# A change to a kernel

A Trainium2 kernel in raw Bass. Each change is traced through the code before it is run; then its result is given, and at the end why.

## The inputs

From the reference program:

~~~python
kernel_name = 'mk_gnn_resnorm_d2_gnn_r8_02ce21'
~~~

The reference program's inputs, by name, type and shape:

~~~text
x: float32 [12500, 160]
src: int32 [200000]
dst: int32 [200000]
edge_attr_3: float32 [200000, 3]
edge_attr_4: float32 [200000, 4]
edge_attr_64: float32 [200000, 64]
node_vec1: float32 [12500, 1]
L0_gnn_Wm_ss: float32 [64, 64]
L0_gnn_Wm_vv: float32 [32, 64]
L0_gnn_Wm_sv: float32 [64, 32]
L0_gnn_Wm_vs: float32 [32, 32]
L0_gnn_Lm_s: float32 [64, 64]
L0_gnn_Lm_v: float32 [32, 32]
L0_gnn_Wu_ss: float32 [64, 64, 64]
L0_gnn_Wu_vv: float32 [32, 32, 64]
L0_gnn_Wu_sv: float32 [64, 32, 32]
L0_gnn_Wu_vs: float32 [32, 64, 32]
L0_gnn_Lu_s: float32 [64, 64]
L0_gnn_Lu_v: float32 [32, 32]
L1_gnn_ln1_w0: float32 [64]
L1_gnn_ln1_b0: float32 [64]
L1_gnn_ln1_w1: float32 [32]
L1_gnn_ln2_w0: float32 [64]
L1_gnn_ln2_b0: float32 [64]
L1_gnn_ln2_w1: float32 [32]
L1_gnn_msrc_ws: float32 [64, 64]
L1_gnn_msrc_wv: float32 [32, 32]
L1_gnn_mdst_ws: float32 [64, 64]
L1_gnn_mdst_bs: float32 [64]
L1_gnn_mdst_wv: float32 [32, 32]
L1_gnn_rw1: float32 [64, 64]
L1_gnn_rb1: float32 [64]
L1_gnn_rg1: float32 [64]
L1_gnn_rbe1: float32 [64]
L1_gnn_rw2: float32 [64, 64]
L1_gnn_rb2: float32 [64]
L1_gnn_rg2: float32 [64]
L1_gnn_rbe2: float32 [64]
L1_gnn_rw3: float32 [64, 224]
L1_gnn_roff: float32 [224]
L1_gnn_lin_ws: float32 [96, 128]
L1_gnn_lin_bs: float32 [128]
L1_gnn_lin_wv: float32 [128, 32]
L1_gnn_alpha_dot: float32 [8, 8]
L1_gnn_proj_ws: float32 [64, 64]
L1_gnn_proj_bs: float32 [64]
L1_gnn_proj_wv: float32 [32, 32]
L1_gnn_f1_ws: float32 [64, 192]
L1_gnn_f1_bs: float32 [192]
L1_gnn_f1_wv: float32 [32, 64]
L1_gnn_f2_ws: float32 [128, 64]
L1_gnn_f2_bs: float32 [64]
L1_gnn_f2_wv: float32 [64, 32]
~~~

## The kernel

This version passes the check below. Parts that the changes do not touch are left out, as marked.

~~~python
from contextlib import ExitStack
import numpy as np
import concourse.bass as bass
from concourse import mybir
from concourse.alu_op_type import AluOpType as ALU
F32 = mybir.dt.float32
I32 = mybir.dt.int32
BF16 = mybir.dt.bfloat16
ACT = mybir.ActivationFunctionType
AX = mybir.AxisListType
REAL_N, REAL_E = 12500, 200000
R = 128
NT, ET = 100, 1568
N, E = NT * R, ET * R
GT = 4
S, V = 64, 32
# ... lines 17 to 24 left out
HEADS = 8
# ... lines 26 to 61 left out
    def sb(self, name, shape, dt=F32):
        return self.ctx.enter_context(self.nc.sbuf_tensor(name, shape, dt))
# ... lines 64 to 70 left out
def bc(ap, count, at):
    shape = list(ap.shape)
    return ap.unsqueeze(at).broadcast_to(shape[:at] + [count] + shape[at:])
def gate(eng, k):
    eng.wait_ge(k["ready"], 4)
# ... lines 76 to 110 left out
def edge_ranks(nc, m, k, ps, dstI, before, lower, LR, baseI, BASE):
    own = ExitStack()
    NB = -(-ET // 128)
    with own:
# ... lines 115 to 120 left out
        here, vec, counted, kept, out_s = (mm.sem("er_" + n) for n in ("here", "vec", "counted", "kept", "out"))
# ... lines 122 to 178 left out
def node_ranks(nc, m, k, ps, P, lower, nodes, T0, TD):
    own = ExitStack()
    with own:
        mm = Mem(nc, own)
        low = mm.sb("nr_low", [128, 128])
        within, cols, upto, some = (mm.sb("nr_" + n, [128, NT]) for n in ("within", "cols", "upto", "some"))
# ... lines 185 to 218 left out
SB = ET // GT
STEPS = 8
PASSES = SB // STEPS
class At:
    def __init__(self, t, r):
        self.t, self.r = t, r
    def n(self, per, plus=0, back=0):
        return self.t * (STEPS * per) + ((self.r - back) * per + plus)
    def before(self, i):
        return isinstance(self.t, int) and self.t * STEPS + self.r < i
    def groups(self, plus=0):
        return self.t * (STEPS // 4) + (self.r // 4 + plus)
    def uses(self, per, plus=0):
        return self.t * per + plus
    def plus(self, d):
        return At(self.t + (self.r + d) // STEPS, (self.r + d) % STEPS)
    def within(self):
        return not isinstance(self.t, int) or self.t < PASSES
# ... lines 237 to 241 left out
def layer0_edges(nc, m, k, ps, W, T0, index, rows_src, LR, baseI, iota, attr, sums, es, H):
    own = ExitStack()
    UW = MSG0 + 2
    with own:
        mm = Mem(nc, own)
        sb, sem = mm.sb, mm.sem
# ... lines 248 to 262 left out
        ranked, picked, spread, measured, multiplied, u_ready, q_ready, summed, total_ready = (sem("e0_" + n) for n in (
# ... lines 264 to 273 left out
        with nc.Block() as block:
# ... lines 275 to 359 left out
            def _(dve):
                def messages(i):
# ... lines 362 to 370 left out
                    if not i.before(1):
                        gate(dve, k)
                        dve.wait_ge(u_ready, i.n(1, 1, 1))
                    to = u[:, p]
# ... lines 375 to 380 left out
                    if i.r % 4 == 2:
                        gate(dve, k)
                        dve.wait_ge(scaled_here, i.uses(2, i.r // 4 + 1))
                    dve.tensor_tensor(to[:, :, V:MSG0], far[:], g[:, :, X:2 * X], ALU.add).then_inc(multiplied, 1)
# ... lines 385 to 388 left out
                    dve.tensor_reduce(to[:, :, 0:V], prod[:].rearrange("n c i u -> n c u i"), AX.X,
                                      ALU.add).then_inc(u_ready, 1)
                def selections(i):
                    p, s, gp = i.r % 2, i.r % 4, i.r // 4
                    gate(dve, k)
                    dve.wait_ge(local_here[gp], i.uses(16, 16))
# ... lines 395 to 399 left out
                def equals(i):
                    p, s, gp = i.r % 2, i.r % 4, i.r // 4
                    gate(dve, k)
                    dve.wait_ge(row_here[gp], i.uses(16, 16))
                    gate(dve, k)
                    dve.wait_ge(at_here[gp], i.uses(16, 16))
# ... lines 406 to 408 left out
                    dve.tensor_tensor(q[:, p], row[:, gp, GT * R * s:GT * R * s + GT * R].rearrange("r (c e) -> r c e", c=GT),
                                      bc(at[:, gp, 4 * s:4 * s + 4], R, 2), ALU.is_equal).then_inc(q_ready, 1)
# ... lines 411 to 466 left out
            def _(pe):
                def spread_out(i):
                    p, s = i.r % 2, i.r % 4
                    gate(pe, k)
                    pe.wait_ge(picked, i.n(1, 1))
                    gate(pe, k)
                    pe.wait_ge(win_here[s], i.uses(256, 128 * (i.r // 4) + 128))
                    if not i.before(1):
                        gate(pe, k)
                        pe.wait_ge(multiplied, i.n(1))
                    for c in range(GT):
                        pe.matmul(g[:, c, :], pick[:, p, R * c:R * c + R], win[:, s, c, :], start=True, stop=True
                                  ).then_inc(spread, 1)
                def add_equal(i):
                    p = i.r % 2
                    gate(pe, k)
                    pe.wait_ge(u_ready, i.n(1, 1))
# ... lines 484 to 506 left out
            def _(act):
# ... lines 508 to 516 left out
                def evacuate(i):
# ... lines 518 to 520 left out
                    if not i.before(4):
                        gate(act, k)
                        act.wait_ge(placed, i.n(1, 1, 4))
                        for c in range(GT):
                            gate(act, k)
                            act.wait_ge(added[p][c], i.uses(64, 16 * (i.r // 2) - 16))
                    act.activation(total[:, i.r % 4], out, ACT.Copy).then_inc(total_ready, 1)
# ... lines 528 to 547 left out
class Radial:
    def __init__(self, m, k, ps, W, es, H):
        self.k, self.W, self.H, self.es = k, W, H, es
# ... lines 551 to 556 left out
        self.cleared, self.upped, self.squared, self.varied, self.logged, self.rooted, self.scaled, self.silued = (
            m.sem("r_" + n) for n in ("cleared", "upped", "squared", "varied", "logged", "rooted", "scaled", "silued"))
# ... lines 559 to 565 left out
    def store(self, sp, t, less):
        gate(sp, self.k)
        sp.wait_ge(self.silued, t * 4 + (8 + less))
# ... lines 569 to 574 left out
    def hidden(self, pe, i, p, lay):
# ... lines 576 to 578 left out
        if lay == 0:
            gate(pe, self.k)
            pe.wait_ge(self.here[p], i.uses(32, 16 * (i.r // 4) + 16))
        elif not i.before(4):
            gate(pe, self.k)
            pe.wait_ge(self.silued, i.groups() * 4)
# ... lines 585 to 613 left out
    def normalise(self, dve, i, slot):
        gate(dve, self.k)
        dve.wait_ge(self.rooted, i.n(1, 1))
        if not i.before(8):
            gate(dve, self.k)
            dve.wait_ge(self.silued, i.groups(-1) * 4)
# ... lines 620 to 622 left out
    def silu(self, act, i, slots):
# ... lines 624 to 626 left out
        for slot in slots:
# ... lines 628 to 632 left out
            act.activation((self.h, self.h2)[lay][:, p, :], y[:, slot, :], ACT.Silu,
                           bias=self.W["rb"][:, b + 2:b + 3], scale=self.W["rb"][:, b + 1:b + 2]).then_inc(self.silued, 1)
def layer0_tables(nc, m, k, ps, x, xT, W, rank, T0):
# ... lines 636 to 638 left out
    with own:
# ... lines 640 to 644 left out
        with nc.Block() as block:
# ... lines 646 to 670 left out
            def _(act):
                for q in range(NT // 2):
# ... lines 673 to 677 left out
                    act.activation(out[:, b, j:j + 2, 0:320].rearrange("n c (a w) -> n c a w", a=2)[:, :, :, 0:S],
                                   of[:, :, 0:128].rearrange("n c (a w) -> n c a w", a=2), ACT.Copy).then_inc(kept_s, 1)
                    act.activation(out[:, b, j:j + 2, 320:352], of[:, :, 128:160], ACT.Copy).then_inc(kept_s, 1)
# ... lines 681 to 723 left out
class Loads:
    def __init__(self, m, name):
        self.loaded, self.zeroed, self.tiles, self.loads = m.sem(name + "_loaded"), m.sem(name + "_zeroed"), [], []
    def add(self, loads, also=()):
# ... lines 728 to 734 left out
    def begin(self, sp):
        sp.wait_ge(self.zeroed, len(self.tiles))
        for _, to, of in self.loads:
            sp.dma_start(to, of).then_inc(self.loaded, 16)
# ... lines 739 to 753 left out
class Group:
    def __init__(self, turn, p):
        self.turn, self.p = turn, p
    def n(self, per, plus=0, back=0):
        return self.turn * (2 * per) + ((self.p - back) * per + plus)
    def uses(self, per):
        return self.turn * per + per
    def before(self, i):
        return isinstance(self.turn, int) and 2 * self.turn + self.p < i
    def plus(self, d):
        return Group(self.turn + (self.p + d) // 2, (self.p + d) % 2)
    def within(self):
        return not isinstance(self.turn, int) or self.before(NG)
# ... lines 767 to 774 left out
def node_update0(nc, m, k, ps, W, xT, xG, sums, X1, TS, TD, rank):
    own = ExitStack()
    with own:
        mm = Mem(nc, own)
        sb, sem = mm.sb, mm.sem
# ... lines 780 to 795 left out
        summed, turned, ag_kept, a0_up, a0_kept, copied, a1_up, a1_kept, ones_set = (sem("n1_" + n) for n in (
# ... lines 797 to 805 left out
        add = dict(op0=ALU.mult, op1=ALU.add)
        with nc.Block() as block:
            @block.sync
            def _(sp):
# ... lines 810 to 851 left out
                def store_x(c):
                    gate(sp, k)
                    sp.wait_ge(normed1, c.n(2, 2))
                    to = X1[bass.ds(c.n(1), 1)].rearrange("g x n -> (g x) n")
                    sp.dma_start(to[0:S], x1s[:]).then_inc(x_stored, 16)
                    sp.dma_start(to[S:X], x1v[:]).then_inc(x_stored, 16)
# ... lines 858 to 941 left out
            def _(dve):
                def scalars(g, s):
# ... lines 944 to 948 left out
                    dve.tensor_tensor(z[:, s % 4], z[:, s % 4], bc(ps[:, A1, :], 4, 1), ALU.mult).then_inc(z_ready, 1)
                def mixed(g, s):
                    to = p1[:, s % 2]
                    if s == 0:
# ... lines 953 to 955 left out
                        dve.wait_ge(x_here[g.p], g.uses(96))
# ... lines 957 to 961 left out
                    dve.tensor_tensor(to, bc(ps[:, G1, :], 3, 1), ast[:, g.p], ALU.mult).then_inc(weighed, 1)
# ... lines 963 to 967 left out
                    dve.tensor_tensor(p2[:], bc(ps[:, G2, :], 3, 1), xst[:, g.p], ALU.mult).then_inc(weighed, 1)
# ... lines 969 to 1029 left out
            def _(pe):
                I = k["ident"]
                def turn(g):
                    gate(pe, k)
                    pe.wait_ge(summed, g.n(3, 3))
                    if not g.before(1):
                        gate(pe, k)
                        pe.wait_ge(a1_kept, g.n(3))
                    for j in range(4):
                        e = slice(R * j, R * j + R)
                        last = pe.transpose(ps[0:V3, A0, e], a[:, j, 0:V3], I[:])
                    last.then_inc(turned, 1)
# ... lines 1042 to 1058 left out
                def maps(g, s):
                    if s == 0:
                        gate(pe, k)
                        pe.wait_ge(x_here[g.p], g.uses(96))
# ... lines 1063 to 1099 left out
                def total(bank, s_rows, v_rows, done):
                    ones = k["ones"]
                    pe.matmul(ps[0:V3, bank, :], ones[0:S, 0:V3], s_rows, start=True, stop=False)
                    pe.matmul(ps[0:V3, bank, :], ones[0:V3, 0:V3], v_rows, start=False, stop=True).then_inc(done, 1)
# ... lines 1104 to 1181 left out
            def _(act):
                eps = W["eps"]
                def keep_turned(g):
                    gate(act, k)
                    act.wait_ge(turned, g.n(1, 1))
# ... lines 1187 to 1189 left out
                    act.activation(agT[:], ps[0:V3, A0, :], ACT.Copy).then_inc(ag_kept, 1)
                def keep0(g):
# ... lines 1192 to 1198 left out
                    act.activation(a0[:, g.p, :], ps[:, A1, :], ACT.Copy).then_inc(a0_kept, 1)
                def copy4(g, i):
# ... lines 1201 to 1206 left out
                    act.activation(four[:].rearrange("n (j r v) -> n j r v", j=4, r=4),
                                   bc(a[:, :, V3 + V * i:V3 + V * i + V], 4, 2), ACT.Copy).then_inc(copied, 1)
                def keep1(g, i):
# ... lines 1210 to 1216 left out
                    act.activation(ast[:, g.p, i, :], ps[:, A0, :], ACT.Copy).then_inc(a1_kept, 1)
                def keep_u(c):
# ... lines 1219 to 1223 left out
                    act.activation(ys[:], ps[0:S, U0, :], ACT.Copy).then_inc(u0_kept, 1)
# ... lines 1225 to 1229 left out
                    act.activation(yv[:], ps[0:V3, U1, :], ACT.Copy).then_inc(u1_kept, 1)
# ... lines 1231 to 1279 left out
                def keep_rows(c, r):
# ... lines 1281 to 1287 left out
                    act.activation(rows[:, r], ps[:, C0:C0 + 2, 0:2 * X], ACT.Copy).then_inc(rows_kept, 1)
                def body(g):
# ... lines 1290 to 1314 left out
                    if b.within():
# ... lines 1316 to 1335 left out
    W = dict(s=m.sb("w_s", [S, 160]), v=m.sb("w_v", [V3, 192]))
# ... lines 1337 to 1344 left out
        W[n] = m.sb("w_" + n, shape)
# ... lines 1346 to 1366 left out
def prepare1(nc, mm, k, W):
    rsv, rvs = W["raw_sv"], W["raw_vs"]
    scale_all(nc, mm, k, "w0", [(W["s"][:], INV8), (W["v"][:], INV_SQRT32)])
    turned = mm.sem("w1_permuted")
    with nc.Block() as block:
        @block.vector
        def _(dve):
            dve.memset(W["eps"][:], EPS).then_inc(turned, 1)
            dve.tensor_copy(W["usv"][:].rearrange("u (w v) -> u w v", v=V),
                            rsv[:].rearrange("u v w -> u w v")).then_inc(turned, 1)
            dve.tensor_copy(W["uvs"][:].rearrange("v (w u) -> v w u", u=V),
                            rvs[:].rearrange("v u w -> v w u")).then_inc(turned, 1)
            dve.wait_ge(turned, 3)
# ... lines 1380 to 1384 left out
    with nc.Block() as block:
        @block.vector
        def _(dve):
            I = k["ident"]
            for r in (V, 2 * V):
                dve.tensor_copy(W["stack"][r:r + V, :].rearrange("u (a v) -> u a v", a=2)[:, :, r - V:r],
                                bc(I[r:r + V, r:r + V], 2, 1)).then_inc(twice, 1)
            for n, r in (("lus", S), ("luv", V3)):
                dve.scalar_tensor_tensor(out=W[n][:], in0=I[0:r, 0:r], scalar=2.0, in1=W[n][:], op0=ALU.mult, op1=ALU.add
                                         ).then_inc(twice, 1)
            dve.wait_ge(twice, 4)
def weights2(m, w, W, loading):
    for n, shape in dict(r1=[128, 128], r2=[128, 128], avg=[128, 128], rb=[128, 8], r3=[128, 224], la=[128, 2, HEADS, 8],
                         lb=[128, HEADS, 16], lc=[128, HEADS, 16], ad=[128, S]).items():
        W[n] = m.sb("w_" + n, shape)
# ... lines 1400 to 1405 left out
    loads += [(W["r3"], W["r3"][0:S, :], w["rw3"]), (W["r3"], W["r3"][S:S + 1, :], row_of(w["roff"], 224)),
              (W["la"], W["la"][0:S + V + 1, 0], w["lin_by_head"][:, :, 0:8]), (W["la"], W["la"][0:S + V + 1, 1], w["lin_by_head"][:, :, 8:16]),
              (W["ad"], W["ad"][:], w["alpha_dot"].rearrange("(a h) k -> a (h k)", a=1).broadcast_to([128, S]))]
    vectors = w["lin_wv"].rearrange("u (h j) -> u h j", h=HEADS)
    loads += [(W["lb"], W["lb"][0:S, :, 12:16], vectors[0:S]), (W["lb"], W["lb"][S:128, :, 0:4], vectors[S:128]),
              (W["lc"], W["lc"][0:S, :, 4:8], vectors[S:128]), (W["lc"], W["lc"][S:128, :, 8:12], vectors[S:128])]
    W["mean"] = m.sb("w2_mean", [128, 8])
    loading.add(loads, [W["avg"]])
def prepare2(nc, m, k, ps, W):
    scale_all(nc, m, k, "w2", [(W["lb"][0:S], SQ3), (W["lb"][S + V:128], SQ3 / SQ2), (W["lc"][V:2 * V], SQ3 / SQ2),
                               (W["lc"][S + V:128], SQ3 / SQ2)])
    done, turned = m.sem("w2_done"), m.sem("w2_turned")
    mean = W["mean"]
    with nc.Block() as block:
        @block.vector
        def _(dve):
# ... lines 1422 to 1436 left out
            step(dve.tensor_scalar(W["ad"][:], W["ad"][:], 0.4, None, ALU.mult))
            dve.wait_ge(turned, 1)
            step(dve.tensor_tensor(W["rb"][:, 0:6:3], W["rb"][:, 0:6:3], ps[:, 0, 0:6:3], ALU.subtract))
        @block.tensor
        def _(pe):
            pe.wait_ge(done, 2)
            pe.matmul(ps[:, 0, 0:6], W["avg"][:], W["rb"][:, 0:6], start=True, stop=True).then_inc(turned, 1)
            pe.wait_ge(turned, 1)
# ... lines 1445 to 1473 left out
SEG = 21
ROW = HEADS * SEG
KEPT = ROW + HEADS
def layer1_edges(nc, m, k, ps, W, TS, TD, index, LR, BASE, iota, dstI, rows_dst, heads_dst, H, yx, TOT):
    own = ExitStack()
    with own:
        mm = Mem(nc, own)
        sb, sem = mm.sb, mm.sem
# ... lines 1482 to 1486 left out
        hh = sb("e1_h", [128, 2, GT * R])
        m_ = sb("e1_m", [R, 4, GT, X])
        prod, cA, cB, cr = (sb("e1_" + n, [R, GT, 3, V]) for n in ("prod", "cA", "cB", "cr"))
# ... lines 1490 to 1496 stand in the diff
        mask, fwd, top = sb("e1_mask", [128, R + 1]), sb("e1_fwd", [128, R]), sb("e1_top", [128, R])
        q = sb("e1_q", [R, 2, GT, R])
        tot = sb("e1_tot", [R, 2, 16, KEPT])
# ... lines 1500 to 1505 left out
        blank, picked, spread, far_kept, q_ready = (sem("e1_" + n) for n in ("blank", "picked", "spread", "far_kept", "q_ready"))
        stored = [sem(f"e1_stored{s}") for s in range(STEPS)]
        ones_set, crossed, mixed, w_ready, d_ready, turned, kept, mapped, outs, by_y, freed = (sem("e1_" + n) for n in (
            "ones_set", "crossed", "mixed", "w_ready", "d_ready", "turned", "kept", "mapped", "outs", "by_y", "freed"))
        silued, logit, xT, apart, masked, forward, scanned, mT, shifted = (sem("e1_" + n) for n in (
            "silued", "logit", "xT", "apart", "masked", "forward", "scanned", "mT", "shifted"))
# ... lines 1512 to 1525 stand in the diff
            return val[:, gp].rearrange("r c (h x) -> r (c h) x", x=SEG)[:, :, 0]
        begun = sem("e1_begun")
        with nc.Block() as block:
            @block.sync
            def _(sp):
# ... lines 1531 to 1539 left out
                def load_windows(i):
                    s = i.r % 4
                    if s == 0:
                        sp.sem_inc(asked, 1)
                        gate(sp, k)
                        sp.wait_ge(base_here[i.r // 4], i.uses(16, 16))
# ... lines 1546 to 1566 left out
                def store(i, back):
                    j = i.r - back
                    slot = j % STEPS
                    sp.wait_ge(mkept, i.uses(2, j // 4 + 1))
                    sp.sem_inc(asked, 1)
                    gate(sp, k)
                    sp.wait_ge(totkept, i.n(2, 2, back))
                    sp.dma_start(TOT[bass.ds(i.n(1, 0, back), 1)].rearrange("g c r x -> (g r) c x"),
                                 tot[:, slot // 4, 4 * (slot % 4):4 * (slot % 4) + 4, :]).then_inc(stored[slot], 16)
                def body(t):
                    final = isinstance(t, int) and t == PASSES - 1
                    for r in range(STEPS):
                        i, ahead = At(t, r), At(t, r).plus(4)
                        if ahead.within():
# ... lines 1581 to 1619 left out
                passes(sp, body)
                for r in range(6):
                    store(At(PASSES, r), 6)
                for s in range(STEPS):
# ... lines 1624 to 1637 stand in the diff
                        if r % 4 == 0:
                            gate(pool, k)
                            pool.wait_ge(at_here[gp], i.uses(16, 16))
                        for c in range(GT):
                            if c % 2 == 0:
                                gate(pool, k)
                                pool.wait_ge(far_kept, i.n(2, c // 2 + 1))
                                pool.sem_inc(begun, 1)
                                gate(pool, k)
# ... lines 1647 to 1657 stand in the diff
                    p, s, gp = i.r % 2, i.r % 4, i.r // 4
                    gate(dve, k)
                    dve.wait_ge(local_here[gp], i.uses(16, 16))
                    if not i.before(2):
# ... lines 1662 to 1665 left out
                def sums(i):
                    s = i.r % 4
                    gate(dve, k)
                    dve.wait_ge(rows_here[s], i.uses(128, 64 * (i.r // 4) + 64))
                    vec = m_[:, s, :, S:X].rearrange("n c (i u) -> n c i u", i=3)
                    y = [bc(yx[:, j:j + 3, bass.ds(i.n(4), GT)].rearrange("n i c -> n c i"), V, 3) for j in range(3)]
# ... lines 1672 to 1679 left out
                    dve.tensor_tensor(cr[:], cA[:], cB[:], ALU.subtract).then_inc(mixed, 1)
                def weigh(i):
                    p, s = i.r % 2, i.r % 4
                    gate(dve, k)
# ... lines 1684 to 1690 stand in the diff
                                      bc(m_[:, s, :, 0:S], 2, 2), ALU.mult)
                    dve.tensor_tensor(to[:, :, :, 0], bc(w4[:, :, 128:160], 3, 2), vec, ALU.mult)
                    gate(dve, k)
                    dve.wait_ge(mixed, i.n(1, 1))
                    dve.tensor_tensor(to[:, :, :, 1], bc(w4[:, :, 192:224], 3, 2), cr[:], ALU.mult)
                    dve.tensor_tensor(d[:, p, :, 0, S:S + V], w4[:, :, 160:192], dot[:], ALU.mult).then_inc(d_ready, 1)
                def members(i):
                    j = i.r - 5
                    slot, gp = j % STEPS, j % STEPS // 4
                    cols = slice(4 * (slot % 4), 4 * (slot % 4) + 4)
                    gate(dve, k)
                    dve.wait_ge(row_here[gp], i.uses(16, 16 * (j // STEPS) + 16))
                    if not i.before(7):
                        gate(dve, k)
                        dve.wait_ge(summed, i.n(2, 2, 7))
                    dve.tensor_tensor(q[:, j % 2], row[:, gp, R * cols.start:R * cols.stop].rearrange(
                        "r (c e) -> r c e", c=GT), bc(dstI[:, 0, bass.ds(i.n(4, 0, 5), GT)], R, 2), ALU.is_equal
                                      ).then_inc(q_ready, 1)
# ... lines 1709 to 1733 stand in the diff
                    dve.wait_ge(dh_here[gp], i.uses(16, 16 * (i.r // 4)))
                    dve.tensor_tensor(mask[:, 1:R], dh[:, gp, 1:R], dh[:, gp, 0:R - 1], ALU.not_equal).then_inc(apart, 1)
                    gate(dve, k)
                    dve.wait_ge(apart, i.groups(0))
# ... lines 1738 to 1751 left out
                def shift(i):
                    gate(dve, k)
                    dve.wait_ge(mT, i.groups(0))
                    to = logits(1 - i.r // 4)
                    dve.tensor_tensor(to, to, ps[0:R, 7, 128:256], ALU.subtract).then_inc(shifted, 1)
                def body(t):
# ... lines 1758 to 1763 stand in the diff
                            scans(i)
                        if i.plus(4).within():
                            selections(i.plus(4))
                        if not i.before(1):
                            results(i.plus(-1))
# ... lines 1769 to 1784 left out
                sums(At(0, 0))
                weigh(At(0, 0))
                passes(dve, body)
                results(At(PASSES - 1, STEPS - 1))
                scans(At(PASSES, 0))
# ... lines 1790 to 1795 stand in the diff
                def weights(i):
                    p = i.r % 2
                    gate(pe, k)
                    pe.wait_ge(h_here[p], i.uses(64, 16 * (i.r // 2) + 16))
# ... lines 1800 to 1805 left out
                def spread_out(i, half, to, after):
                    p, s = i.r % 2, i.r % 4
                    if half == 0:
                        gate(pe, k)
                        pe.wait_ge(picked, i.n(1, 1))
                        gate(pe, k)
                        pe.wait_ge(win_here[s], i.uses(256, 128 * (i.r // 4) + 128))
                    if after is not None:
                        gate(pe, k)
                        pe.wait_ge(*after)
                    for c in (2 * half, 2 * half + 1):
                        last = pe.matmul(to[:, c % 2], pick[:, p, R * c:R * c + R], win[:, s, c, :], start=True, stop=True)
                    last.then_inc(spread, 1)
                def turn(i, j):
                    p = i.r % 2
                    gate(pe, k)
# ... lines 1822 to 1828 stand in the diff
                def totals(i, half):
                    j = i.r - 6
                    slot = j % STEPS
                    gate(pe, k)
                    pe.wait_ge(u_ready, i.n(1, 1, 6))
                    gate(pe, k)
                    pe.wait_ge(q_ready, i.n(1, 1, 6))
                    if not (i.before(7) and half == 0):
                        gate(pe, k)
                        pe.wait_ge(totkept, i.n(2, half, 6))
                    for c in (2 * half, 2 * half + 1):
                        last = pe.matmul(tot2[:, c % 2], q[:, j % 2, c, :], val[:, slot // 4, 4 * (slot % 4) + c, :],
                                         start=True, stop=True)
# ... lines 1842 to 1864 stand in the diff
                    pe.wait_ge(logit, i.n(1))
                    if not i.before(8):
                        gate(pe, k)
                        pe.wait_ge(mkept, i.groups(-1))
                    pe.transpose(ps[:, 7, 0:R], logits(1 - i.r // 4), I[:]).then_inc(xT, 1)
                def tops_down(i):
                    gate(pe, k)
                    pe.wait_ge(scanned, i.groups(0))
                    pe.transpose(ps[0:R, 7, 128:256], top[:], I[:]).then_inc(mT, 1)
                def body(t):
# ... lines 1875 to 1902 stand in the diff
                for r in range(3):
                    for half in range(2):
# ... lines 1905 to 1912 stand in the diff
                    for half in range(2):
                        totals(At(PASSES, r), half)
            @block.scalar
            def _(act):
                def weigh_up(i):
                    gp = 1 - i.r // 4
                    gate(act, k)
                    act.wait_ge(shifted, i.groups(0))
                    act.activation(logits(gp), logits(gp), ACT.Exp).then_inc(exped, 1)
                    if not i.before(13):
                        for s in range(4):
                            gate(act, k)
                            act.wait_ge(stored[4 * gp + s], i.uses(16, 16 * (i.r // 4) - 16))
                    act.activation(tot[:, gp, :, ROW:KEPT], ps[0:R, 7, 128:256].rearrange("r (c h) -> r c h", h=HEADS),
                                   ACT.Copy).then_inc(mkept, 1)
                def keep_far(i, half, of):
                    gate(act, k)
                    act.wait_ge(spread, i.n(2, half + 1))
                    if half == 0 and not i.before(4):
                        gate(act, k)
                        act.wait_ge(d_ready, i.n(1, 1, 4))
# ... lines 1934 to 1945 stand in the diff
                    gate(act, k)
                    act.wait_ge(summed, i.n(2, half + 1, 6))
                    if not i.before(14):
                        gate(act, k)
                        act.wait_ge(stored[slot], i.uses(16, 16 * (j // STEPS)))
                    at0 = 4 * (slot % 4) + 2 * half
                    act.activation(tot[:, slot // 4, at0:at0 + 2, 0:ROW], tot2, ACT.Copy).then_inc(totkept, 1)
# ... lines 1953 to 1959 stand in the diff
                    act.activation(silu[:, p], alpha4, ACT.Tanh, scale=0.5).then_inc(outs, 1)
                    if not here.before(8):
                        gate(act, k)
                        act.wait_ge(summed, here.n(2, 2, 8))
                    act.activation(values(i)[:, :, :, 1:9], scalars4, ACT.Copy).then_inc(outs, 1)
                def body(t):
                    for r in range(STEPS):
                        i = At(t, r)
# ... lines 1968 to 1992 stand in the diff
                        keep_totals(At(PASSES, r), half)
def node_places(nc, m, k, first, steps, lanes, lower, runs, nodes, P, ps, sums, cleared, loading):
    own = ExitStack()
    KC = 25
    NB = -(-ET // 128)
    with own:
# ... lines 1999 to 2011 left out
        with nc.Block() as block:
            @block.sync
            def _(sp):
                for to, of in ((firstI, first), (at, steps), (lane, lanes), (low, lower)):
                    sp.dma_start(to[:], of).then_inc(here, 16)
# ... lines 2017 to 2034 left out
            def _(dve):
# ... lines 2036 to 2045 left out
                step(dve.tensor_tensor(reached[:], bc(first_f[:], NT + 1, 2), bc(at[:], NB, 1), ALU.is_ge))
# ... lines 2047 to 2053 left out
                step(dve.tensor_tensor(by_lane[:], bc(first_f[:], 128, 2), bc(lane[:], NB, 1), ALU.is_equal))
# ... lines 2055 to 2070 left out
                for c in range(0, NT, KC):
# ... lines 2072 to 2074 left out
                    for j, (op, to) in enumerate(((ALU.is_le, upto), (ALU.is_equal, same))):
                        settled()
                        step(dve.tensor_tensor(flags[:, j, 0:wide], dst_rows[:, of, 1:R + 1], bc(nodes[:, of], R, 2), op))
                        settled()
                        step(dve.tensor_reduce(to[:, of], flags[:, j, 0:wide], AX.X, ALU.add))
# ... lines 2080 to 2089 left out
                step(dve.tensor_copy(P["last"][:], upto[:]))
                step(dve.tensor_copy(P["before"][:], tile_f[:]))
# ... lines 2092 to 2099 left out
def carry(nc, m, k, ps, ends, spread, TOT, CTAB, loading):
    own = ExitStack()
    NB = -(-ET // 128)
    HI = ROW - 128
    with own:
        mm = Mem(nc, own)
        sb = mm.sb
        rows = sb("cy_rows", [128, NB, KEPT])
        to = [sb("cy_t0", [128, ET]), sb("cy_t1", [HI, ET]), sb("cy_top", [HEADS, ET])]
        e3 = sb("cy_ends", [HEADS, 3, ET], I32)
        pen, run, old, alpha, beta = (sb("cy_" + n, [HEADS, ET]) for n in ("pen", "run", "old", "alpha", "beta"))
        by = sb("cy_by", [128, ET])
        here, turned, kept, vec, exped, spread_s, back, out_s = (mm.sem("cy_" + n) for n in (
            "here", "turned", "kept", "vec", "exped", "spread", "back", "out"))
# ... lines 2114 to 2116 left out
        with nc.Block() as block:
            @block.sync
            def _(sp):
# ... lines 2120 to 2122 left out
                sp.dma_start(e3[:], ends.rearrange("(a j) n -> a j n", a=1).broadcast_to([HEADS, 3, ET])).then_inc(here, 16)
                loading.begin(sp)
                for b in range(NB):
                    sp.wait_ge(back, b + 1)
# ... lines 2127 to 2133 left out
            def _(pe):
                pe.wait_ge(here, 16 * NB + 16)
                for b in range(NB):
                    if b >= 2:
                        pe.wait_ge(kept, 3 * (b - 1))
# ... lines 2139 to 2142 left out
                    last.then_inc(turned, 1)
                pe.wait_ge(exped, 2)
                for j in range(2):
                    wide = cols[j].stop - cols[j].start
                    for x, w in enumerate((beta, alpha)):
# ... lines 2148 to 2152 left out
                        last.then_inc(turned, 1)
                pe.wait_ge(vec, 12)
                for b in range(NB):
                    if b >= 2:
                        pe.wait_ge(back, b - 1)
                    for j in range(3):
                        wide = cols[j].stop - cols[j].start
                        src = (to[0], to[1], run)[j]
                        last = pe.transpose(ps[0:span(b), 2 * (b % 2), cols[j]], src[:, 128 * b:128 * b + span(b)],
                                            k["ident"][0:wide, 0:wide])
                    last.then_inc(turned, 1)
            @block.vector
            def _(dve):
# ... lines 2166 to 2177 left out
                dve.wait_ge(kept, 3 * NB)
# ... lines 2179 to 2183 left out
                for j in range(2):
                    dve.wait_ge(turned, NB + 2 * j + 1)
# ... lines 2186 to 2191 left out
                    dve.wait_ge(turned, NB + 2 * j + 2)
# ... lines 2193 to 2197 left out
            def _(act):
                for b in range(NB):
                    act.wait_ge(turned, b + 1)
                    for j in range(3):
                        wide = cols[j].stop - cols[j].start
                        act.activation(to[j][:, 128 * b:128 * b + span(b)],
                                       ps[0:wide, 2 * (b % 2) + j // 2, 256 * (j % 2):256 * (j % 2) + span(b)], ACT.Copy
                                       ).then_inc(kept, 1)
                act.wait_ge(vec, 10)
                act.activation(beta[:], beta[:], ACT.Exp).then_inc(exped, 1)
                act.activation(alpha[:], alpha[:], ACT.Exp).then_inc(exped, 1)
                for b in range(NB):
                    act.wait_ge(turned, NB + 4 + b + 1)
                    act.activation(rows[0:span(b), b, :], ps[0:span(b), 2 * (b % 2), 0:KEPT], ACT.Copy).then_inc(back, 1)
# ... lines 2212 to 2214 left out
        W[n] = m.sb("w_" + n, shape)
# ... lines 2216 to 2226 left out
def prepare3(nc, m, k, ps, W):
    made, shifted, ready = (m.sem("w3_" + n) for n in ("made", "shifted", "ready"))
    with nc.Block() as block:
# ... lines 2230 to 2235 left out
        def _(dve):
            I, raw = k["ident"], W["pw"][0:ROW // 2, :, S:128]
            dve.tensor_scalar(W["xm"][0:S, 0:S], I[0:S, 0:S], -1.0 / S, None, ALU.add).then_inc(made, 1)
            dve.tensor_scalar(W["xm"][0:S, S:128], I[0:S, 0:S], 2.0, None, ALU.mult).then_inc(made, 1)
# ... lines 2240 to 2251 left out
def node_update1(nc, m, k, ps, W, X1, nodevec, P, TOT, CTAB, out):
    own = ExitStack()
    with own:
        mm = Mem(nc, own)
        sb, sem = mm.sb, mm.sem
# ... lines 2257 to 2266 left out
        blank, ones_set, turned, kept, projected, squared_v, squared_s, var_up, logged, rooted, normed, kept_y0, va2_made = (
            sem("n2_" + n) for n in ("blank", "ones_set", "turned", "kept", "projected", "squared_v", "squared_s", "var_up",
# ... lines 2269 to 2283 left out
        add = dict(op0=ALU.mult, op1=ALU.add)
# ... lines 2285 to 2288 left out
        with nc.Block() as block:
# ... lines 2290 to 2321 left out
            def _(pool):
                for h, (c0, n) in enumerate(tiles_of):
                    if h >= 2:
                        pool.wait_ge(turned, starts[h - 1])
# ... lines 2326 to 2330 left out
            def _(dve):
# ... lines 2332 to 2388 left out
                def merge_weights(h):
# ... lines 2390 to 2393 left out
                    dve.tensor_tensor(tb, tb, bc(P["apart"][:, c0:c0 + n], HEADS, 2), ALU.add).then_inc(mvec, 1)
# ... lines 2395 to 2455 left out
            def _(pe):
                I, ones = k["ident"], k["ones"]
                def turn(g):
                    h = chunk_of[g]
                    pe.wait_ge(merged, h + 1)
                    if g:
                        pe.wait_ge(logged, 2 * g)
                    for j, bank in enumerate((T0, T1)):
                        for c in range(4):
                            rows = ga[:, h % 2, 4 * (g - starts[h]) + c, 84 * j:84 * j + 84]
                            last = pe.transpose(bank[0:ROW // 2, R * c:R * c + R], rows, I[:])
                    last.then_inc(turned, 1)
                def project(g):
                    p = g % 2
                    pe.wait_ge(kept, 2 * g + 2)
# ... lines 2471 to 2474 left out
                    for bank, c, x, own in ((PS, 0, xs, W["xm"]), (PV, 128, xv, I)):
                        pe.matmul(bank, W["pw"][:, 0, c:c + 128], aT[:, 0, :], start=True, stop=False)
                        pe.matmul(bank, W["pw"][:, 1, c:c + 128], aT[:, 1, :], start=False, stop=False)
                        pe.matmul(bank, own[:], x[:, p, :], start=False, stop=True).then_inc(projected, 1)
# ... lines 2479 to 2502 left out
                def total(bank, s_rows, v_rows, done):
                    pe.matmul(bank, ones[:], s_rows, start=True, stop=False)
                    pe.matmul(bank, ones[:], v_rows, start=False, stop=True).then_inc(done, 1)
# ... lines 2506 to 2533 left out
            def _(act):
                eps = W["eps"]
                def keep(g):
                    act.wait_ge(turned, g + 1)
                    if g:
                        act.wait_ge(projected, 2 * g)
                    for j, bank in enumerate((T0, T1)):
                        act.activation(aT[0:ROW // 2, j, :], bank[0:ROW // 2], ACT.Copy).then_inc(kept, 1)
# ... lines 2542 to 2620 left out
        ps = ctx.enter_context(nc.psum_tensor("ps", [128, 8, 512], F32))
# ... lines 2622 to 2637 left out
        W = {n: m.sb("w_" + n, shape) for n, shape in dict(rows=[1, 384], ln1=[V3, 3], ln2=[V3, 3],
                                                           eps=[128, 1]).items()}
# ... lines 2640 to 2695 left out
    before = np.concatenate([np.full(1, -1, dst.dtype), tiles[:-1, -1]])
# ... lines 2697 to 2717 left out
    both = np.concatenate([ws, bs[None]], 0)
# ... lines 2719 to 2732 left out
~~~

## The check

Each version is built for the chip and then run in the instruction-level simulator with its race detector on. The run must end, and the outputs must be finite and agree with the reference within bounds. A version can fail by a data race, a semaphore race, a deadlock, NaN or inf, wrong values, a read of memory that it has not written, or a refusal by the build. The simulator fills memory that was never written with NaN and refuses most reads of bytes that still belong to an earlier tile.

## Change 1, to the kernel above

~~~diff
--- before.py
+++ after.py
@@ -1490,7 +1490,6 @@
         dot = sb("e1_dot", [R, GT, V])
         d = sb("e1_d", [R, 2, GT, 3, 128])
         dT = sb("e1_dT", [128, 3, GT * R])
-        oT = sb("e1_oT", [128, 2, GT * R])
         turn_by_y = sb("e1_by_y", [R, GT * HEADS, 12])
         silu = sb("e1_silu", [R, 2, GT, S])
         val = sb("e1_val", [R, 2, 16, ROW])
@@ -1512,14 +1511,15 @@
         exped, mkept, u_ready, summed, totkept = (sem("e1_" + n) for n in (
             "exped", "mkept", "u_ready", "summed", "totkept"))
         w4 = ps[0:R, 0:2, :].rearrange("r b (c x) -> r (b c) x", c=2)
-        out4 = ps[0:R, 4:6, :].rearrange("r b (c x) -> r (b c) x", c=2)
+        scalar_out4 = ps[0:R, 4, :].rearrange("r (c x) -> r c x", c=GT)
+        vector_out4 = ps[0:R, 5, :].rearrange("r (c x) -> r c x", c=GT)
         tot2 = ps[0:R, 6, :].rearrange("r (c x) -> r c x", c=2)[:, :, 0:ROW]
-        alpha4, scalars4 = out4[:, :, 0:S], out4[:, :, S:128].rearrange("r c (h x) -> r c h x", x=8)
-        vectors4 = out4[:, :, 128:256].rearrange("r c (h x) -> r c h x", x=16)
+        alpha4, scalars4 = scalar_out4[:, :, 0:S], scalar_out4[:, :, S:128].rearrange("r c (h x) -> r c h x", x=8)
+        vectors4 = vector_out4.rearrange("r c (h x) -> r c h x", x=16)
         def values(i):
             return val[:, i.r // 4, 4 * (i.r % 4):4 * (i.r % 4) + 4].rearrange("r c (h x) -> r c h x", x=SEG)
         def bank(i, j):
-            return 2 + (7 * i.r + j) % 2
+            return 2 + (5 * i.r + j) % 2
         def far2(i, half):
             return ps[0:R, bank(i, half), 0:2 * X].rearrange("r (c x) -> r c x", c=2)
         def logits(gp):
@@ -1624,14 +1624,6 @@
                     sp.wait_ge(stored[s], 16 * PASSES)
             @block.gpsimd
             def _(pool):
-                def weighted(i, back):
-                    j = i.r - back
-                    slot, gp = j % STEPS, j % STEPS // 4
-                    gate(pool, k)
-                    pool.wait_ge(exped, i.uses(2, j // 4 + 1))
-                    u = val[:, gp, 4 * (slot % 4):4 * (slot % 4) + 4].rearrange("r c (h x) -> r (c h) x", x=SEG)
-                    pool.tensor_tensor(u[:, :, 1:SEG], u[:, :, 1:SEG], bc(u[:, :, 0], SEG - 1, 2), ALU.mult
-                                       ).then_inc(u_ready, 1)
                 def body(t):
                     for r in range(STEPS):
                         i, gp = At(t, r), r // 4
@@ -1647,11 +1639,7 @@
                             col = 4 * (r % 4) + c
                             pool.indirect_dma_start(m_[:, r % 4, c, :], None, TS, bass.IndirectOffsetOnAxis(
                                 ap=at[:, gp, col:col + 1], axis=0), compute_op=ALU.add).then_inc(rows_here[r % 4], 16)
-                        if not i.before(8):
-                            weighted(i, 8)
                 passes(pool, body)
-                for r in range(8):
-                    weighted(At(PASSES, r), 8)
             @block.vector
             def _(dve):
                 def selections(i):
@@ -1684,7 +1672,7 @@
                     dve.wait_ge(w_ready, i.n(1, 1))
                     if not i.before(2):
                         gate(dve, k)
-                        dve.wait_ge(turned, i.n(5, 3, 2))
+                        dve.wait_ge(turned, i.n(3, 3, 2))
                     vec = m_[:, s, :, S:X].rearrange("n c (i u) -> n c i u", i=3)
                     to = d[:, p].rearrange("r c j x -> r c (j x)")[:, :, S + 128:384].rearrange("r c (i a u) -> r c i a u", i=3, a=2)
                     dve.tensor_tensor(d[:, p, :, 0:2, 0:S], w4[:, :, 0:128].rearrange("r c (a u) -> r c a u", a=2),
@@ -1709,25 +1697,37 @@
                 def results(i):
                     p = i.r % 2
                     gate(dve, k)
-                    dve.wait_ge(outs, i.n(2, 2))
+                    dve.wait_ge(outs, i.n(2, 1))
+                    s3 = silu[:, p].rearrange("r c (h x) -> r c h x", h=HEADS)
+                    dve.scalar_tensor_tensor(out=silu[:, p], in0=silu[:, p], scalar=1.5, in1=alpha4, op0=ALU.add, op1=ALU.mult
+                                             ).then_inc(silued, 1)
+                    gate(dve, k)
+                    dve.wait_ge(mapped, i.n(2, 2))
                     for x in range(3):
                         last = dve.tensor_tensor(
                             turn_by_y[:, :, 4 * x:4 * x + 4].rearrange("r (c h) j -> r c h j", c=GT),
                             vectors4[:, :, :, 12:16], bc(bc(yx[:, x, bass.ds(i.n(4), GT)], HEADS, 2), 4, 3), ALU.mult)
                     last.then_inc(by_y, 1)
-                    s3 = silu[:, p].rearrange("r c (h x) -> r c h x", h=HEADS)
-                    dve.scalar_tensor_tensor(out=silu[:, p], in0=silu[:, p], scalar=1.5, in1=alpha4, op0=ALU.add, op1=ALU.mult
-                                             ).then_inc(silued, 1)
+                    gate(dve, k)
+                    dve.wait_ge(silued, i.n(2, 1))
+                    dve.tensor_tensor(silu[:, p], silu[:, p], bc(W["ad"][0:R, :], GT, 1), ALU.mult).then_inc(silued, 1)
+                    gate(dve, k)
+                    dve.wait_ge(outs, i.n(2, 2))
                     gate(dve, k)
                     dve.wait_ge(by_y, i.n(1, 1))
                     dve.tensor_tensor(values(i)[:, :, :, 9:SEG], vectors4[:, :, :, 0:12],
                                       turn_by_y[:].rearrange("r (c h) x -> r c h x", c=GT), ALU.add).then_inc(freed, 1)
                     gate(dve, k)
-                    dve.wait_ge(silued, i.n(2, 1))
-                    dve.tensor_tensor(silu[:, p], silu[:, p], bc(W["ad"][0:R, :], GT, 1), ALU.mult).then_inc(silued, 1)
-                    gate(dve, k)
                     dve.wait_ge(silued, i.n(2, 2))
                     dve.tensor_reduce(values(i)[:, :, :, 0], s3, AX.X, ALU.add).then_inc(logit, 1)
+                def weighted(i):
+                    j = i.r - 6
+                    slot, gp = j % STEPS, j % STEPS // 4
+                    gate(dve, k)
+                    dve.wait_ge(exped, i.uses(2, j // 4 + 1))
+                    u = val[:, gp, 4 * (slot % 4):4 * (slot % 4) + 4].rearrange("r c (h x) -> r (c h) x", x=SEG)
+                    dve.tensor_tensor(u[:, :, 1:SEG], u[:, :, 1:SEG], bc(u[:, :, 0], SEG - 1, 2), ALU.mult
+                                      ).then_inc(u_ready, 1)
                 def scans(i):
                     gp = 1 - i.r // 4
                     gate(dve, k)
@@ -1758,6 +1758,8 @@
                     for r in range(STEPS):
                         i, after = At(t, r), At(t, r + 1) if r + 1 < STEPS else At(t + 1, 0)
                         more = not (isinstance(t, int) and t == PASSES - 1 and r == STEPS - 1)
+                        if not i.before(6):
+                            weighted(i)
                         if more:
                             sums(after)
                         if r % 4 == 1 and not i.before(5):
@@ -1790,6 +1792,8 @@
                 shift(At(PASSES, 0))
                 for r in range(5):
                     members(At(PASSES, r))
+                for r in range(6):
+                    weighted(At(PASSES, r))
             @block.tensor
             def _(pe):
                 I = k["ident"]
@@ -1822,7 +1826,7 @@
                     if j < 2 and i.plus(3).within():
                         pe.wait_ge(far_kept, i.plus(3).n(2, j + 1))
                     else:
-                        pe.wait_ge(kept, i.n(5, j - 1))
+                        pe.wait_ge(kept, i.n(3, j - 1))
                     for c in range(GT):
                         last = pe.transpose(ps[:, bank(i, 2 + j), R * c:R * c + R], d[:, p, c, j, :], I[0:R, 0:R])
                     last.then_inc(turned, 1)
@@ -1842,23 +1846,27 @@
                     last.then_inc(summed, 1)
                 def map_scalars(i):
                     gate(pe, k)
-                    pe.wait_ge(kept, i.n(5, 2))
-                    pe.matmul(ps[:, bank(i, 5), :], W["la"][:].rearrange("u a h x -> u (a h x)"), dT[:, 0, :], start=True, stop=True
-                              ).then_inc(turned, 1)
+                    pe.wait_ge(kept, i.n(3, 1))
+                    if not i.before(1):
+                        gate(pe, k)
+                        pe.wait_ge(outs, i.n(2))
+                        gate(pe, k)
+                        pe.wait_ge(silued, i.n(2, -1))
+                    for c in range(GT):
+                        last = pe.matmul(scalar_out4[:, c], dT[:, 0, R * c:R * c + R],
+                                         W["la"][:].rearrange("u a h x -> u (a h x)"), start=True, stop=True)
+                    last.then_inc(mapped, 1)
                 def map_vectors(i):
                     gate(pe, k)
-                    pe.wait_ge(kept, i.n(5, 3))
-                    pe.matmul(ps[:, bank(i, 6), :], W["lb"][:].rearrange("u h x -> u (h x)"), dT[:, 1, :], start=True, stop=False)
-                    pe.matmul(ps[:, bank(i, 6), :], W["lc"][:].rearrange("u h x -> u (h x)"), dT[:, 2, :], start=False, stop=True
-                              ).then_inc(turned, 1)
-                def turn_back(i, j):
-                    gate(pe, k)
-                    pe.wait_ge(kept, i.n(5, 4 + j))
-                    if j == 0 and not i.before(1):
+                    pe.wait_ge(kept, i.n(3, 3))
+                    if not i.before(1):
                         gate(pe, k)
                         pe.wait_ge(freed, i.n(1))
                     for c in range(GT):
-                        last = pe.transpose(out4[:, c, 128 * j:128 * j + 128], oT[:, j, R * c:R * c + R], I[:])
+                        pe.matmul(vector_out4[:, c], dT[:, 1, R * c:R * c + R], W["lb"][:].rearrange("u h x -> u (h x)"),
+                                  start=True, stop=False)
+                        last = pe.matmul(vector_out4[:, c], dT[:, 2, R * c:R * c + R],
+                                         W["lc"][:].rearrange("u h x -> u (h x)"), start=False, stop=True)
                     last.then_inc(mapped, 1)
                 def logits_up(i):
                     gate(pe, k)
@@ -1875,28 +1883,23 @@
                     for r in range(STEPS):
                         i, after = At(t, r), At(t, r + 1) if r + 1 < STEPS else At(t + 1, 0)
                         if i.plus(3).within():
-                            spread_out(i.plus(3), 0, far2(i, 0), (far_kept, 5) if i.before(1) else (kept, i.n(5, -1)))
-                        if not i.before(1):
-                            turn_back(i.plus(-1), 0)
-                        if i.plus(3).within():
-                            spread_out(i.plus(3), 1, far2(i, 1), (far_kept, 6) if i.before(1) else (kept, i.n(5)))
-                        if not i.before(1):
-                            turn_back(i.plus(-1), 1)
+                            spread_out(i.plus(3), 0, far2(i, 0), (far_kept, 5) if i.before(1) else (kept, i.n(3, -1)))
+                            spread_out(i.plus(3), 1, far2(i, 1), (far_kept, 6) if i.before(1) else (kept, i.n(3)))
                         if not (isinstance(t, int) and t == PASSES - 1 and r == STEPS - 1):
                             weights(after)
                         gate(pe, k)
                         pe.wait_ge(d_ready, i.n(1, 1))
                         turn(i, 0)
                         turn(i, 1)
+                        map_scalars(i)
+                        turn(i, 2)
                         if not i.before(6):
                             totals(i, 0)
-                        turn(i, 2)
+                        map_vectors(i)
+                        if not i.before(6):
+                            totals(i, 1)
                         if r % 4 == 1 and not i.before(5):
                             tops_down(i)
-                        map_scalars(i)
-                        if not i.before(6):
-                            totals(i, 1)
-                        map_vectors(i)
                         if r % 4 == 0 and not i.before(4):
                             logits_up(i)
                 pe.wait_ge(ones_set, 2)
@@ -1905,8 +1908,6 @@
                         spread_out(At(0, r), half, far2(At(0, 0), half), (far_kept, 2 * r + half - 1) if r else None)
                 weights(At(0, 0))
                 passes(pe, body)
-                for j in range(2):
-                    turn_back(At(PASSES - 1, STEPS - 1), j)
                 logits_up(At(PASSES, 0))
                 tops_down(At(PASSES, 0))
                 for r in range(6):
@@ -1934,12 +1935,11 @@
                     act.activation(m_[:, i.r % 4, 2 * half:2 * half + 2, :], of, ACT.Copy).then_inc(far_kept, 1)
                 def keep(i, j):
                     gate(act, k)
-                    act.wait_ge(turned, i.n(5, j + 1))
+                    act.wait_ge(turned, i.n(3, j + 1))
                     if not i.before(1):
                         gate(act, k)
                         act.wait_ge(mapped, i.n(2))
-                    to = dT[:, j, :] if j < 3 else oT[:, j - 3, :]
-                    act.activation(to, ps[:, bank(i, 2 + j), :], ACT.Copy).then_inc(kept, 1)
+                    act.activation(dT[:, j, :], ps[:, bank(i, 2 + j), :], ACT.Copy).then_inc(kept, 1)
                 def keep_totals(i, half):
                     j = i.r - 6
                     slot = j % STEPS
@@ -1953,7 +1953,7 @@
                 def results(i):
                     p, here = i.r % 2, i.plus(1)
                     gate(act, k)
-                    act.wait_ge(mapped, i.n(2, 2))
+                    act.wait_ge(mapped, i.n(2, 1))
                     if not i.before(2):
                         gate(act, k)
                         act.wait_ge(logit, i.n(1, -1))
@@ -1968,25 +1968,20 @@
                         if i.plus(3).within():
                             keep_far(i.plus(3), 0, far2(i, 0))
                             keep_far(i.plus(3), 1, far2(i, 1))
-                        if not i.before(1):
-                            results(i.plus(-1))
+                        if r % 4 == 2 and not i.before(6):
+                            weigh_up(i.plus(-1))
                         keep(i, 0)
                         keep(i, 1)
+                        keep(i, 2)
+                        results(i)
                         if not i.before(6):
                             keep_totals(i, 0)
-                        keep(i, 2)
-                        keep(i, 3)
-                        if not i.before(6):
                             keep_totals(i, 1)
-                        if r % 4 == 1 and not i.before(5):
-                            weigh_up(i)
-                        keep(i, 4)
                 act.preload_act_table_set("exp_and_others")
                 for r in range(3):
                     for half in range(2):
                         keep_far(At(0, r), half, far2(At(0, 0), half))
                 passes(act, body)
-                results(At(PASSES - 1, STEPS - 1))
                 weigh_up(At(PASSES, 1))
                 for r in range(6):
                     for half in range(2):
~~~

### Trace

1. The hunks, in diff order.
- Buffers: `oT` goes.
- PSUM views: `out4` (banks 4-5) splits into `scalar_out4` (bank 4) and `vector_out4` (bank 5). `bank` goes from 7 to 5 uses a step over banks 2-3.
- Pool: `weighted(i, 8)` and its eight-trip epilogue go, and with them the Pool wait on `exped` and the increment of `u_ready`.
- DVE: `weigh` waits on `turned` at 3 a step. `results` is reordered, with waits on `outs` and `mapped`. A new `weighted(i)` lags by 6, runs at the head of each step, and has six trips at the end after `members`.
- PE: `turn` counts `kept` by 3. `map_scalars` and `map_vectors` write `[R, 128]` blocks directly. `turn_back` goes. `totals` and `tops_down` move.
- ACT: `keep` has three copies a step. `results(i)` runs in step i, and `weigh_up(i.plus(-1))` runs at r%4==2.

2. Do the banks still alternate? For even r, the five uses far0, far1, turn0, turn1, turn2 take banks 2,3,2,3,2. For odd r they take 3,2,3,2,3.
- For odd r, `far2(i, 0)` takes bank 3, last used by turn1 of step i-1. Its copy makes `kept` 3(i-1)+2 = 3i-1, which is `i.n(3,-1)`.
- Half 1 takes bank 2, last used by turn2, and waits for 3i.
- turn2 reuses turn0's bank and waits for `i.n(3, 1)`.
- In the last three steps without far loads, j=0 and j=1 wait for 3i-1 and 3i.

Every reuse is covered.

3. Are the new matmuls right? `scalar_out4[:, c]` = dT[:,0,block c].T @ la, with la flattened to 128 columns (a,h,x). That matches alpha in 0:64 and scalars in 64:128.
- For the vectors, each c runs a start/stop pair to completion before the next start. The Trainium skill's PSUM page says a start clears the bits of the whole bank, not the data. The pair for c=0 is finished by then, so nothing is lost.
- Operands are F32 in SBUF, output is F32 in one bank, and both groups are legal.

4. Are the output banks free before rewriting?
- `map_scalars(i)` waits for `outs` 2i (both ACT reads of step i-1) and `silued` 2i-1 (the DVE read of element i-1's alpha4).
- `map_vectors(i)` waits for `freed` i, whose instruction waited for `by_y`, so all readers of bank 5 are finished.
- dT is rewritten only after `mapped` 2i.

These close.

5. Can ACT and DVE meet in bank 4? DVE now waits only for `outs` 2i+1 (the tanh) before reading `alpha4`. ACT may then be reading `scalars4` in the same bank under its second `activation`. Formerly DVE waited for 2i+2. The PSUM page says two engines in one bank and quadrant collide, reads against reads included. The bytes are disjoint and both accesses are reads, so whether the race detector reports it is not settled by the printed lines. This remains a possible fault, dependent on timing.

6. Is `values` ordered for the moved multiply? ACT writes 1:9 after `summed` 2i-12, and DVE waits for `outs` 2i+2 before writing 9:21. `weighted` of element e runs at step e+6. By then DVE has waited for `mapped` 2(e+1)+2, which PE raised only after `freed` e+1, so the own-engine write is observed. The SBUF data are ordered.

7. Are the `exped` counts right? `weighted(i)` waits for `i.uses(2, j // 4 + 1)` with j = r-6.
- i=6: j=0, count 1, element 0.
- i=9 (t=1, r=1): j=-5, floor -2, count 1, element 3.
- i=10: j=-4, count 2, element 4.

Producers: ACT step 6 runs `weigh_up(5)`, and step 10 runs `weigh_up(9)`. Groups of four match.

8. Does the body run without a cycle? Take step 9.
- DVE starts with `weighted`, element 3, with `exped` 1 from ACT step 6.
- PE `map_vectors(9)` needs `freed` 9 from DVE `results(8)` in step 9. That needs `outs` 18 from ACT step 8.
- `totals(9, 0)` needs `u_ready` 4, `q_ready` 4 (members in step 8) and `totkept` 6.
- `totals(9, 1)` needs `totkept` 7, which ACT raises after `results(9)`. That needs `mapped` 19, already raised by `map_scalars(9)`.
- `tops_down(9)` follows, for `shift`. The call site of `shift` in the body is left out. It must lie in this step or earlier, because the passing ACT's `weigh_up(9)` preceded `keep(9, 4)`, needed by DVE step 10.

A middle trip goes through.

9. Does the body's `members(i)` agree with the lag? It waits for `summed` `i.n(2, 2, 7)` = 2(i-6), so totals of elements 0..i-7 are done. Those needed `weighted` up to step i-1, already issued on DVE. Its call line is left out, but the counts close for any place in step i.

10. Does the epilogue hold? SB = 1568/4 = 392, PASSES = 49. The body's last DVE `weighted`, At(48,7), handles element 385, so `u_ready` ends the body at 386. After that DVE issues, in order, `results`, `scans`, `shift`, then `for r in range(5): members(At(PASSES, r))`, then `for r in range(6): weighted(At(PASSES, r))`.
- r=0: `members` waits for `summed` ≥ 49·16 + (0-7)·2+2 = 772, elements 0..385. PE's body `totals` at step 391 covers element 385. It passes.
- r=1: it waits for 784 + (1-7)·2+2 = 774, that is, element 386. `before(7)` is false at 393, so the wait is issued.

11. Who raises `summed` to 774? Only `totals`, two a step. Element 386 is `totals(At(PASSES, 0), half)` in PE's epilogue. It first waits for `u_ready` `i.n(1, 1, 6)` = 392 + (0-6)+1 = 387. `u_ready` stands at 386, and its 387th increment comes from `weighted(At(PASSES, 0))`, which DVE issues after the whole `members` loop. DVE's queue is strict FIFO, so the multiply cannot pass the blocked wait. Pool no longer raises `u_ready`: its function and its eight trips are removed.

12. Could anything break that circle? `summed` at half 0 of element 386 would be 773, still behind the same `u_ready` wait. ACT's `keep_totals` waits for `summed`, and SP's stores wait for `totkept`, so neither advances it. In the passing kernel Pool supplied the multiplies independently of DVE's `members`. Moving them behind `members` on one queue makes DVE wait on PE and PE wait on DVE.

13. Weighing. The deadlock in the layer-1 epilogue is certain on every schedule: DVE stops at `members(At(49,1))` wanting 774 and PE stops at `totals(At(49,0))` wanting 387. The bank-4 read against read of step 5 is earlier in time but only possible, and its reporting is doubtful. The forecast is a run that never ends.

Verdict before the run: it deadlocks (chance of passing: 3 in 100).

### Result

The version failed with a data race.

~~~text
PsumBankConflict: PSUM bank conflict (core 0): DVE READ(ps) and the earlier Activation READ(ps) both use PSUM bank 4, partitions 0-31, and nothing orders them: the earlier instruction is Activation instruction #3846 and engine DVE is only synchronized with Activation instructions through #3845.
Prior Instruction I-22524 : ACT Activation out=[dt.float32@e1_val_set+1:[[5376, 128], [21, 32], [1, 8]]] in=[dt.float32@ps_set+2112:[[4096, 128], [128, 4], [1, 64]], 0, 1, 0] func=ActivationFunctionType.Copy  update:S[e1_outs]++1
Current Instruction I-18689 : DVE TensorScalarPtr wait:S[e1_outs]>=1 out=[dt.float32@e1_silu_set:[[512, 128], [1, 256]]] in=[dt.float32@e1_silu_set:[[512, 128], [1, 256]], 1.5, dt.float32@ps_set+2048:[[4096, 128], [128, 4], [1, 64]]] op0=AluOpType.add reverse0=False op1=AluOpType.mult reverse1=False apply_transpose=False is_tensor_scalar_addr=False is_scalar_tensor_tensor=True is_tensor_tensor_scan=False negate_second_output=False  update:S[e1_silued]++1
~~~

## Trying a fix

Step 5 found this: DVE's `alpha4` read waits for `outs` 1, so Activation #3846, the `scalars4` copy, is unordered in bank 4. `outs` 2i+2 supplies that order. Steps 10-12's epilogue deadlock still lies behind it, so here `weighted` is interleaved with `members`.

~~~diff
--- before.py
+++ after.py
@@ -1698,5 +1698,5 @@
                     p = i.r % 2
                     gate(dve, k)
-                    dve.wait_ge(outs, i.n(2, 1))
+                    dve.wait_ge(outs, i.n(2, 2))
                     s3 = silu[:, p].rearrange("r c (h x) -> r c h x", h=HEADS)
                     dve.scalar_tensor_tensor(out=silu[:, p], in0=silu[:, p], scalar=1.5, in1=alpha4, op0=ALU.add, op1=ALU.mult
@@ -1791,8 +1791,8 @@
                 scans(At(PASSES, 0))
                 shift(At(PASSES, 0))
-                for r in range(5):
-                    members(At(PASSES, r))
                 for r in range(6):
                     weighted(At(PASSES, r))
+                    if r < 5:
+                        members(At(PASSES, r))
             @block.tensor
             def _(pe):
~~~

DVE now reads bank 4 only after both ACT reads. The second copy needs `summed` 2i-12, which PE raises by step i-1, so the earlier wait closes no circle. In the epilogue `weighted` raises `u_ready` to 387 before `members` wants `summed` 774, and the trips still number six and five. The remaining risk is a left-out wait, perhaps one that relied on the order Pool's removed multiplies gave. Passing is likelier than not. Chance of passing: 77 in 100.

The patched version passed the check.

The run confirms that waiting for both `outs` increments before the `alpha4` read cures the bank conflict, and that the patched epilogue ends; it was not run on a chip. No run tested the interleaving of `weighted` and `members` alone, so that hunk is not proven by itself. The patch gives up the overlap of DVE's multiply with ACT's second copy, and leaves the later `outs` wait redundant.

## Why change 1 failed

The rule comes from the Trainium skill's PSUM page: two engines in one bank and quadrant at once collide, reads against reads and disjoint columns included. Before the change, `dve.wait_ge(outs, i.n(2, 2))` stood ahead of the `alpha4` read and protected it. On a chip, if the two reads overlap, the run can end with error 1004, and the reads can return wrong data.

The trace in hindsight. Step 5 found the exact pair, then left it open because "whether the race detector reports it is not settled by the printed lines". That was the error: the check counts a PSUM bank conflict as a data race, and the page that step 5 cites already makes disjoint reads collide. Step 13 then called it "only possible" and forecast a run that never ends; that forecast was wrong too, as the check stopped at the bank conflict first. The order is missing from the first trip on, and the detector reported the missing order itself.

The epilogue deadlock of steps 10 to 12 recounts correctly, but it lies behind the body's 392 steps and no run reached it unpatched. The patched version issues `weighted(At(PASSES, r))` ahead of each `members(At(PASSES, r))`.

To carry over. When a change lowers a wait count on a semaphore that another engine raises as its PSUM accesses finish, list what that engine still does in the same bank and quadrant after that count: accesses of two engines that nothing orders conflict there, reads of disjoint columns included. Rank such a missing order by its first trip, ahead of a deadlock in the epilogue.
